# Adaptive-LayerNorm transformer block with causal attention, shared chunks and routed experts

A Trainium2 kernel in raw Bass, and a series of changes to it. Each change is traced through the code, then its result is given.

One block holds a program for each of the five engines, and semaphores alone order them. SP loads activations and weights and stores results, PE runs split-precision matmuls into named PSUM banks, ScalarE and VectorE evacuate those banks, and Pool computes LayerNorm scales, low halves and gathers. After a startup of modulation and LayerNorm, a loop over heads runs causal attention and accumulates into `acc`. The feed-forward part then adds the shared chunks listed in `BEFORE`, interleaves the expert loop with the chunks in `MOE_CHUNKS`, and adds the chunks in `AFTER` while `combine_beside` brings in the expert rows. Counts such as `down_done`, `down_out`, `routed` and `combined` carry data from one engine to the next.

## The inputs

The reference program's inputs, by name, type and shape:

~~~text
L0_attn_x: float32 [1, 2048, 512]
L0_attn_Q_w: float32 [16, 512, 128]
L0_attn_Q_b: float32 [16, 128]
L0_attn_K_w: float32 [16, 512, 128]
L0_attn_K_b: float32 [16, 128]
L0_attn_V_w: float32 [16, 512, 128]
L0_attn_V_b: float32 [16, 128]
L0_attn_O_w: float32 [16, 128, 512]
L0_attn_O_b: float32 [512]
L0_ffn_Wr: float32 [512, 64]
L0_ffn_router_bias: float32 [64]
L0_ffn_Wg: float32 [64, 512, 128]
L0_ffn_Wu: float32 [64, 512, 128]
L0_ffn_Wd: float32 [64, 128, 512]
L0_ffn_Sg: float32 [2, 512, 512]
L0_ffn_Su: float32 [2, 512, 512]
L0_ffn_Sd: float32 [2, 512, 512]
L0_c: float32 [1, 512]
L0_wmod: float32 [512, 3072]
~~~

## The kernel

This version passes the check below. Parts that the changes do not touch are left out, as marked.

~~~python
from contextlib import ExitStack
import numpy as np
import concourse.bass as bass
from concourse import mybir
F32 = mybir.dt.float32
F32R = mybir.dt.float32r
BF16 = mybir.dt.bfloat16
I32 = mybir.dt.int32
U32 = mybir.dt.uint32
ALU = mybir.AluOpType
ACT = mybir.ActivationFunctionType
AX_X = mybir.AxisListType.X
P = 128
class SbufMap:
    def __init__(self, nc, at):
        self.nc, self.at = nc, at
    def place(self, name, shape, dtype):
        size = int(np.prod(shape[1:])) * (2 if dtype == BF16 else 4)
        t = self.nc.alloc_sbuf_tensor_at(name, list(shape), dtype, offset=self.at)
        self.at += (size + 31) // 32 * 32
        return t
def adaln_block(nc, x, Q_w, Q_b, K_w, K_b, V_w, V_b, O_w, O_b, Wr, router_bias, Wg, Wu, Wd, Sg, Su, Sd,
                c_in, wmod, out):
    _, S, D = x.shape
    H, _, DH = Q_w.shape
    E, _, HE = Wg.shape
    NS, _, HS = Sg.shape
    TOPK = 4
    CAP = 128
    NT = S // P
    DC = D // P
    QB = S // 512
    TB = 4
    SC = NS * HS // P
    EPS = 1e-5
    SCALE = float(DH) ** -0.5
    MASKED = -1e5 / SCALE
    TRASH = E * CAP
    assert DH == P and HE == P and D == 512 and CAP == P
    n2_dram = nc.dram_tensor("n2_dram", [S, D], F32, kind="Internal").ap()
    table_dram = nc.dram_tensor("table_dram", [TRASH + S * TOPK, 1], I32, kind="Internal").ap()
    yb_dram = nc.dram_tensor("yb_dram", [E * CAP, D], F32, kind="Internal").ap()
    with ExitStack() as ctx:
        def sem(name):
            return ctx.enter_context(nc.semaphore(name))
        def bank(name):
            return ctx.enter_context(nc.psum_tensor(name, [P, 512], F32))
        STRIPS, GENS, PTS = 5, 2, 3
        AHEAD = PTS - 1
# ... lines 50 to 119 left out
        EX = 4
        GATHS = 4
# ... lines 122 to 235 left out
        NG = len(order)
        G = {u: n for n, u in enumerate(order)}
        HI = {u: n for n, u in enumerate([u for u in order if u[0] in "qkt"])}
        NHI = len(HI)
        G_PRE, HI_PRE = NG - G["q", 0, 0], NHI - HI["q", 0, 0]
        def nth(kind, j, t, h):
            return h * NG + (G_PRE + G[kind, j, t] + 1)
        def nth_hi(kind, j, h):
            return h * NHI + (HI_PRE + HI[kind, j, 0] + 1)
        def bank_of(kind, j, t):
            return gen[G[kind, j, t] % GENS]
        OUTS_END = NG * H + G_PRE
        LN2_STATS = {(1, 7): 0, (3, 13): 2}
        LN2_ROWS = {(2, 5): 0}
        LN2_CHUNKS = {(j, 8 + ch): (j - 2, ch) for j in (2, 3) for ch in range(DC)}
        CHUNK_SCALED, CHUNK_HI, CHUNK_LO = (3, 6), (3, 12), (3, 14)
        def ln2_bank(b, ch):
            return gen[ch % GENS] if b < 2 else strip[ch % 2]
        def ln2_tmp(b, ch):
            return h2_tmp[0 if b == 0 else ch % 2]
        def units(j):
            return TB * (j + 1)
        def strips_before(j):
            return sum(2 * units(i) for i in range(j))
        def turned_before(j):
            return sum(units(i) for i in range(j))
        NSTRIP, NTURN = strips_before(QB), turned_before(QB)
        assert NG % GENS == 0 and NSTRIP % STRIPS == 0
        def score_units(j):
            return [(t, ch, 512 if ch < j else (t + 1) * P) for t in range(TB) for ch in range(j + 1)]
        def first_col(j, kk):
            return max(0, kk - TB * j) * P
        MOE_CHUNKS = (4,)
        BEFORE = [(c, b) for c in range(MOE_CHUNKS[0]) for b in range(QB)]
        AFTER = [(c, b) for c in range(MOE_CHUNKS[-1] + 1, SC) for b in range(QB)]
        EU = E // (len(MOE_CHUNKS) * QB)
        UNIT_AFTER = (MOE_CHUNKS[-1] + 1) * QB
        COMBINE = {step: pair for pair, step in enumerate((1, 2, 3, 4, 6, 7, 8, 9))}
        GATE, UP, DOWN = range(3)
        GATE_UP, DOWNS = [(strip[3], strip[4])], [gen[1], pv]
        GATE_UP_AFTER, DOWNS_AFTER = GATE_UP + [(strip[2], gen[0])], DOWNS + strip[0:2]
        e_turn, e_gateup, e_out = gen[0], strip[0:2], strip[2]
        r_logitsT = (strip[2], gen[0])
        assert EU % EX == 0 and EU >= 2 * TB
        ROUTING = {2: [("scores", 0), ("best", 0)], 3: [("scores", 1), ("experts", 0)], 4: [("pick", 0), ("best", 1)],
                   5: [("place", 0)], 6: [("rows", 0), ("experts", 1)], 7: [("pick", 1)], 8: [("place", 1)],
                   9: [("rows", 1)]}
        block = ctx.enter_context(nc.Block())
        @block.sync
        def _(sp):
            sp.dma_start(c_col[:], c_in.rearrange("o (c p) -> p (o c)", p=P),
                         allow_slow_non_contiguous=True).then_inc(c_landed, 16)
            wm = wmod.rearrange("(c p) n -> p c n", p=P)
            xt = x.rearrange("o (t p) d -> p (o t) d", p=P)
            w_dram = [w.rearrange("h (c p) d -> h p c d", p=P) for w in (Q_w, K_w, V_w)]
            w_dram.append(O_w.rearrange("h p (c d) -> h p c d", d=P))
            def load_x(b):
                sp.dma_start(acc[:, TB * b:TB * b + TB, :], xt[:, TB * b:TB * b + TB, :]).then_inc(x_landed[b], 16)
            for n, bias in enumerate((Q_b, K_b, V_b)):
                sp.dma_start(bias_rows[H * n:H * n + H, :], bias).then_inc(rows_landed, 16)
            load_x(0)
            sp.dma_start(wmod_sb[:, :, 0:2 * D], wm[:, :, 0:2 * D]).then_inc(mod_landed[0], 16)
            load_x(1)
            sp.dma_start(wmod_sb[:, :, 2 * D:3 * D], wm[:, :, 2 * D:3 * D]).then_inc(mod_landed[1], 16)
            for n in range(3):
                sp.dma_start(raw[n][:], w_dram[n][0]).then_inc(raw_landed[n], 16)
            load_x(2)
            load_x(3)
            sp.dma_start(gob[:], O_b.partition_broadcast(P)).then_inc(ob_landed, 16)
            sp.wait_ge(mod_mm, 3)
            sp.dma_start(wmod_sb[:, :, 0:2 * D], wm[:, :, 3 * D:5 * D]).then_inc(mod_landed[2], 16)
            sp.wait_ge(mod_mm, 4)
            sp.dma_start(wmod_sb[:, :, 2 * D:3 * D], wm[:, :, 5 * D:6 * D]).then_inc(mod_landed[3], 16)
            sp.wait_ge(w_split, 3)
            sp.dma_start(raw[3][:], w_dram[3][0]).then_inc(raw_landed[3], 16)
            with sp.Fori(0, H - 1) as h:
                for n in range(4):
# ... lines 313 to 316 left out
            def store_n2(b):
                sp.wait_ge(ln_norm, NT + TB * b + TB)
                sp.dma_start(n2v[b], n2[:, b % 2]).then_inc(n2_stored[b % 2], 16)
            store_n2(0)
            def load_chunk(c):
                if c >= 1:
                    sp.wait_ge(sw_split, c)
                s, cols = c // (SC // NS), slice(c % (SC // NS) * P, c % (SC // NS) * P + P)
                for part, w in ((GATE, Sg), (UP, Su)):
                    sp.dma_start(s_raw[:, part, :].rearrange("p (c h) -> p c h", c=DC),
                                 w[s].rearrange("(c p) h -> p c h", p=P)[:, :, cols]).then_inc(sw_landed, 16)
                sp.dma_start(s_raw[:, DOWN, :], Sd[s][cols, :]).then_inc(sw_landed, 16)
# ... lines 329 to 344 left out
            def load_expert(i, e):
                for dst, src in ((wg_sb, wg_dram), (wu_sb, wu_dram)):
                    sp.dma_start(dst[:, i, :, :], src[bass.ds(e, 1)].rearrange("o p c h -> (o p) c h")
                                 ).then_inc(e_landed[i], 16)
                sp.dma_start(wd_sb[:, i, :], Wd[bass.ds(e, 1)].rearrange("o p d -> (o p) d")).then_inc(e_landed[i], 16)
            for i in range(EX):
                load_expert(i, i)
            for c in MOE_CHUNKS:
                load_chunk(c)
            sp.wait_ge(scattered, 16 * NT * TOPK)
            sp.dma_start(table[:], table_dram[0:TRASH, :].rearrange("(s e) o -> s (e o)", e=E)
                         ).then_inc(table_landed, 16)
            load_chunk(MOE_CHUNKS[-1] + 1)
            ybv = yb_dram.rearrange("(e s) d -> e s d", s=CAP)
            def store_yb(i, g):
                sp.wait_ge(yb_ready, g * EX + (EX + i + 1))
                sp.dma_start(ybv[bass.ds(g * EX + i, 1)].rearrange("o s d -> (o s) d"), yb[:, i, :]
                             ).then_inc(yb_stored[i], 16)
            with sp.Fori(0, E // EX - 1) as g:
                for i in range(EX):
                    sp.wait_ge(e_down, g * EX + (i + 1))
                    load_expert(i, g * EX + (EX + i))
                    store_yb(i, g)
            for i in range(EX):
                store_yb(i, E // EX - 1)
            for c in range(MOE_CHUNKS[-1] + 2, SC):
                load_chunk(c)
            ov = out.rearrange("o (t p) d -> (o t) p d", p=P)
            sp.wait_ge(combined, NT)
            with sp.Fori(0, NT) as t:
                sp.wait_ge(down_out, t + (NT * (SC - 1) + 1))
                sp.dma_start(ov[bass.ds(t, 1)].rearrange("o p d -> (o p) d"), acc[:, bass.ds(t, 1), :]
                             .rearrange("p o d -> p (o d)")).then_inc(out_stored, 16)
            sp.wait_ge(out_stored, 16 * NT)
        @block.gpsimd
        def _(pool):
            steps = [0]
            def link(ins):
                steps[0] += 1
                ins.then_inc(pool_step, 1)
                pool.wait_ge(pool_step, steps[0])
            def wait_alone(semaphore, value):
                pool.wait_ge(semaphore, value)
                pool.sem_inc(pool_waited, 1)
# ... lines 389 to 397 left out
            nc.gpsimd.memset(neghalf[:], -0.5).then_inc(consts, 1)
            def ln_scales(base, b):
                pool.wait_ge(ln_stats, base + TB * b + TB)
                tiles = slice(TB * b, TB * b + TB)
                link(nc.gpsimd.tensor_scalar(veps[:, tiles], meanvar[:, tiles, 1], EPS, None, ALU.add))
                nc.gpsimd.tensor_tensor(rstd[:, tiles], veps[:, tiles], neghalf[:, tiles], ALU.pow
                                        ).then_inc(ln_rstd, 1)
            pool.wait_ge(consts, 4)
            def ln_lo(b):
                for ch in range(DC):
                    pool.wait_ge(ln_mod, DC * b + ch + 1)
                    cols = slice(512 * b, 512 * b + 512)
                    nc.gpsimd.tensor_tensor(hT_lo[:, ch, cols], h_tmp[:, ch, :], hT_hi[:, ch, cols].bitcast(F32),
                                            ALU.subtract).then_inc(ln_split, 1)
            ln_scales(0, 0)
            pool.wait_ge(mod_out, 1)
            nc.gpsimd.tensor_copy(bias_now[:], biasT[:].rearrange("p (n h) -> p n h", n=3)[:, :, 0]
                                  ).then_inc(bias_ready, 1)
            ln_scales(0, 1)
            ln_lo(0)
            ln_scales(0, 2)
            ln_lo(1)
            ln_scales(0, 3)
            ln_lo(2)
            ln_lo(3)
            def split_lo(n, h):
                pool.wait_ge(w_hi, h * 4 + (n + 1))
                nc.gpsimd.tensor_tensor(w_lo_t[n][:], raw[n][:], w_hi_t[n][:].bitcast(F32), ALU.subtract
                                        ).then_inc(w_split, 1)
            def take_bias(h):
                src = biasT[:].rearrange("p (n h) -> p n h", n=3)[:, :, bass.ds(h, 1)].rearrange("p n o -> p (n o)")
                nc.gpsimd.tensor_copy(bias_now[:], src).then_inc(bias_ready, 1)
            def scale_wo(h):
                pool.wait_ge(raw_landed[3], h * 16 + 16)
                nc.gpsimd.tensor_tensor(raw[3][:].rearrange("p c d -> p (c d)"), raw[3][:].rearrange("p c d -> p (c d)"),
                                        ga_bc[:], ALU.mult).then_inc(wo_scaled, 1)
# ... lines 434 to 467 left out
            pool.wait_ge(table_landed, 16)
            pool.wait_ge(n2_stored[0], 32)
            pool.wait_ge(n2_stored[1], 32)
            with pool.Fori(0, E // EX) as g:
                for i in range(EX):
# ... lines 473 to 492 left out
        def _(act):
# ... lines 494 to 504 left out
            def split_hi(n):
                nc.scalar.activation(w_hi_t[n][:], raw[n][:], ACT.Copy).then_inc(w_hi, 1)
            def gen_hi_of(kind, j, h):
                act.wait_ge(gen_done, nth(kind, j, 0, h))
                src = bank_of(kind, j, 0)
                if kind == "q":
                    act.wait_ge(bias_ready, h + (2 if j == 0 else 1))
                    ins = nc.scalar.activation(qT_hi[:], src[:], ACT.Identity, bias=bias_now[:, 0:1])
                elif kind == "k":
# ... lines 514 to 519 left out
            def exp_rows(j, h):
                for t in range(TB):
                    act.wait_ge(row_logits, h * NT + (TB * j + t + 1))
                    w = (TB * j + t + 1) * P
                    row = probs[:, row_at[t]:row_at[t] + w]
                    nc.scalar.activation(row, row, ACT.Exp, bias=nbias[:, t:t + 1],
                                         accum_out=rsum[:, TB * j + t:TB * j + t + 1]).then_inc(row_probs, 1)
            def split_chunk_hi(c):
                act.wait_ge(sw_scaled, c + 1)
                if c >= 2:
                    act.wait_ge(down_done, NT * (c - 1))
                nc.scalar.activation(s_hi[c % 2][:], s_raw[:], ACT.Copy).then_inc(sw_hi, 1)
# ... lines 532 to 546 left out
            def ln2_mod(b, ch):
                n = NT + DC * b + ch
                act.wait_ge(ln_turned, n + 1)
                if n > NT:
                    act.wait_ge(ln_split, n if b == 0 else n - 1)
                src = ln2_bank(b, ch)
                nc.scalar.activation(h2T_hi[:, ch, 512 * b:512 * b + 512], src[:], ACT.Identity,
# ... lines 554 to 588 left out
            def shared_silu(n, buf, gate):
                act.wait_ge(gate_done, n + 1)
                nc.scalar.activation(sil_s[:, buf, :], gate[:], ACT.Silu).then_inc(silu_done, 1)
            def shared_hi(n, buf):
                act.wait_ge(hs_whole, n + 1)
                nc.scalar.activation(hs_hi[:, buf, :], sil_s[:, buf, :], ACT.Copy).then_inc(hs_hi_ready, 1)
            def router_beside(step):
                if step == 0:
                    act.wait_ge(wr_landed, 16)
# ... lines 598 to 608 left out
                if step in (2, 3):
                    tiles = slice(NT // 2 * (step - 2), NT // 2 * (step - 1))
                    act.wait_ge(r_shift, step - 1)
                    nc.scalar.activation(scores[:, tiles], prod[:, tiles], ACT.Exp).then_inc(r_exp, 1)
            def shared_units(pairs, gate_up, beside):
                for step, (c, b) in enumerate(pairs):
                    n = c * QB + b
                    shared_silu(n, n % 2, gate_up[n % len(gate_up)][0])
                    if b == 1 and c + 1 < SC:
                        split_chunk_hi(c + 1)
                    shared_hi(n, n % 2)
                    beside(step)
            shared_units(BEFORE, GATE_UP, router_beside)
            def expert_T(e, i):
                act.wait_ge(xb_turned, e + (EX + 1))
                for ch in range(DC):
                    ins = nc.scalar.activation(xbT[:, i % 2, P * ch:P * ch + P], e_turn[:, P * ch:P * ch + P],
                                               ACT.Identity, bias=modT[:, 3 * DC + ch:3 * DC + ch + 1],
                                               scale=scale_b[:, ch:ch + 1])
                ins.then_inc(xbT_ready, 1)
            def expert_silu(e, i):
                act.wait_ge(e_gu, e + 1)
                nc.scalar.activation(sil_e[:, i % 2, :], e_gateup[i % 2][:, 0:P], ACT.Silu).then_inc(e_silu, 1)
# ... lines 632 to 647 left out
        def _(dve):
            steps = [0]
            def link(ins):
                steps[0] += 1
                ins.then_inc(dve_step, 1)
                dve.wait_ge(dve_step, steps[0])
# ... lines 654 to 663 left out
            def ln_stat(base, b):
# ... lines 665 to 671 left out
                for t in range(TB * b, TB * b + TB):
                    nc.vector.bn_aggr(meanvar[:, t, :], stats[:, t, :]).then_inc(ln_stats, 1)
            def ln_normalise(base, b, dst):
                dve.wait_ge(ln_rstd, base // TB + b + 1)
                dve.wait_ge(ln_stats, base + TB * b + TB)
                if b >= 2:
                    dve.wait_ge(ln_turned, base + DC * (b - 2) + DC)
                for t in range(TB):
                    i = TB * b + t
                    nc.vector.tensor_scalar(dst[:, b % 2, t, :], acc[:, i, :], meanvar[:, i, 0:1], rstd[:, i:i + 1],
                                            ALU.subtract, ALU.mult).then_inc(ln_norm, 1)
            def columns(first, src):
                tmp = mod_tmp[:, 0, :].rearrange("p (c d) -> p c d", c=DC)
                link(nc.vector.tensor_tensor(tmp, src[:].rearrange("p (c d) -> p c d", c=DC),
                                             ident[:].unsqueeze(1).to_broadcast([P, DC, P]), ALU.mult))
                link(nc.vector.tensor_reduce(modT[:, first:first + DC], tmp, AX_X, ALU.add))
            def scale_of(first, dst):
                nc.vector.tensor_scalar(dst[:], modT[:, first:first + DC], 1.0, None, ALU.add).then_inc(mod_out, 1)
            def gate(src, dst):
                link(nc.vector.tensor_scalar(mod_tmp[:, 0, :], src, 0.0, 2.0, ALU.is_ge, ALU.mult))
                link(nc.vector.scalar_tensor_tensor(mod_tmp[:, 1, :], mod_tmp[:, 0, :], -1.0, src, ALU.add, ALU.mult))
                link(nc.vector.tensor_scalar(mod_tmp[:, 1, :], mod_tmp[:, 1, :], 0.25, None, ALU.max))
                link(nc.vector.scalar_tensor_tensor(dst[:], mod_tmp[:, 0, :], -1.0, mod_tmp[:, 1, :], ALU.add, ALU.mult))
            def gen_out_of(kind, j, t, h):
                src = bank_of(kind, j, t)
                if kind in "qkt":
                    dve.wait_ge(gen_hi, nth_hi(kind, j, h))
                else:
                    dve.wait_ge(gen_done, nth(kind, j, t, h))
                if kind == "q":
                    ins = nc.vector.scalar_tensor_tensor(qT_lo[:], src[:], bias_now[:, 0:1], qT_hi[:].bitcast(F32),
                                                         ALU.add, ALU.subtract)
                elif kind == "k":
                    cols = slice(512 * j, 512 * j + 512)
                    ins = nc.vector.scalar_tensor_tensor(kT_lo[:, cols], src[:], bias_now[:, 1:2],
                                                         kT_hi[:, cols].bitcast(F32), ALU.add, ALU.subtract)
                elif kind == "v":
                    ins = nc.vector.tensor_scalar(vT_f[:], src[:], bias_now[:, 2:3], None, ALU.add)
                elif kind == "t":
                    rows = slice(TB * j, TB * j + TB)
                    ins = nc.vector.tensor_tensor(v_lo[:, rows, :], src[:].rearrange("p (t d) -> p t d", t=TB),
                                                  v_hi[:, rows, :].bitcast(F32), ALU.subtract)
                else:
                    i = TB * j + t
                    if t == 0:
                        dve.wait_ge(rinv_ready, h * QB + (1 if j == QB - 1 else j + 2))
                        dve.wait_ge(resid, TB if j == QB - 1 else NT)
                    ins = nc.vector.scalar_tensor_tensor(acc[:, i, :], src[:], rinv[:, i:i + 1], acc[:, i, :],
                                                         ALU.mult, ALU.add)
                ins.then_inc(gen_out, 1)
            def scores_out(j, h):
                for n, (t, ch, w) in enumerate(score_units(j)):
# ... lines 724 to 726 left out
                    nc.vector.tensor_scalar(probs[:, at:at + w], strip[u % STRIPS][:, 0:w], SCALE, None, ALU.mult,
                                            ALU.max, accum_out=cmax[:, t, ch:ch + 1]).then_inc(strip_out, 1)
                    if ch == j:
                        dve.wait_ge(strip_out, h * NSTRIP + (STRIPS + u + 1))
                        nc.vector.tensor_reduce(nbias[:, t:t + 1], cmax[:, t, 0:j + 1], AX_X, ALU.max, negate=True
                                                ).then_inc(row_logits, 1)
            def ln2_rows(b):
                if b >= 2:
                    dve.wait_ge(n2_stored[b % 2], 16)
                ln_normalise(NT, b, n2)
            def ln2_lo(b, ch):
                dve.wait_ge(ln_mod, NT + DC * b + ch + 1)
                cols = slice(512 * b, 512 * b + 512)
                nc.vector.tensor_tensor(h2T_lo[:, ch, cols], ln2_tmp(b, ch)[:], h2T_hi[:, ch, cols].bitcast(F32),
                                        ALU.subtract).then_inc(ln_split, 1)
            def scale_chunk(c):
                dve.wait_ge(sw_landed, 48 * (c + 1))
                nc.vector.tensor_tensor(s_raw[:, DOWN, :], s_raw[:, DOWN, :], gb_bc[:], ALU.mult).then_inc(sw_scaled, 1)
            def split_chunk_lo(c):
                dve.wait_ge(sw_hi, c + 1)
                nc.vector.tensor_tensor(s_lo[c % 2][:], s_raw[:], s_hi[c % 2][:].bitcast(F32), ALU.subtract
                                        ).then_inc(sw_split, 1)
# ... lines 749 to 775 left out
            def head(h, last):
                for j in range(QB):
                    gen_out_of("t", j, 0, h)
                    scores_out(j, h)
                    if j < QB - 1 or not last:
                        for kind in "qkv":
                            gen_out_of(kind, (j + 1) % QB, 0, h)
                    else:
                        dve.wait_ge(gen_out, nth("t", j, 0, h) + GENS)
                        dve.sem_inc(gen_done, 3)
# ... lines 786 to 789 left out
            def split_lo(n):
                dve.wait_ge(w_hi, n + 1)
                nc.vector.tensor_tensor(w_lo_t[n][:], raw[n][:], w_hi_t[n][:].bitcast(F32), ALU.subtract
                                        ).then_inc(w_split, 1)
            def ln_stat_of(b):
                dve.wait_ge(x_landed[b], 16)
                ln_stat(0, b)
            dve.wait_ge(mod_mm, 1)
            nc.vector.tensor_copy(biasT[:], pv[:, 0:3 * H]).then_inc(mod_out, 1)
            ln_stat_of(0)
            ln_normalise(0, 0, n1)
            ln_stat_of(1)
            dve.wait_ge(mod_mm, 2)
            columns(0, gen[0])
            dve.wait_ge(mod_mm, 3)
            columns(DC, gen[1])
            scale_of(DC, scale_a)
            dve.wait_ge(mod_out, 2)
            dve.sem_inc(gen_out, GENS)
            ln_normalise(0, 1, n1)
            for n in range(3):
                split_lo(n)
            ln_stat_of(2)
            dve.wait_ge(mod_mm, 4)
            gate(strip[4][:], ga_bc)
            dve.sem_inc(mod_out, 1)
            ln_normalise(0, 2, n1)
            ln_stat_of(3)
            gen_out_of("q", 0, 0, -1)
            ln_normalise(0, 3, n1)
            dve.wait_ge(mod_mm, 5)
            columns(3 * DC, pv)
            dve.sem_inc(mod_out, 1)
            dve.wait_ge(mod_mm, 6)
            columns(4 * DC, strip[4])
            scale_of(4 * DC, scale_b)
            gen_out_of("k", 0, 0, -1)
            dve.wait_ge(ob_landed, 16)
            nc.vector.tensor_tensor(gob[:], ga_bc[:], gob[:], ALU.mult).then_inc(gob_ready, 1)
            dve.wait_ge(mod_mm, 7)
            gate(pv[:], gb_bc)
            gen_out_of("v", 0, 0, -1)
            dve.wait_ge(mod_out, 5)
            dve.wait_ge(gob_ready, 1)
# ... lines 834 to 845 left out
            for t in range(TB):
                dve.wait_ge(gen_done, OUTS_END + t + 1)
                i = NT - TB + t
                nc.vector.scalar_tensor_tensor(acc[:, i, :], gen[t % GENS][:], rinv[:, i:i + 1], acc[:, i, :],
                                               ALU.mult, ALU.add).then_inc(gen_out, 1)
            dve.wait_ge(gen_out, GENS + OUTS_END + TB)
            ln2_rows(2)
            ln_stat(NT, QB - 1)
            def shared_mult(n, buf, up):
                dve.wait_ge(up_done, n + 1)
                dve.wait_ge(silu_done, n + 1)
                nc.vector.tensor_tensor(sil_s[:, buf, :], up[:], sil_s[:, buf, :], ALU.mult).then_inc(hs_whole, 1)
            def shared_lo(n, buf):
                dve.wait_ge(hs_hi_ready, n + 1)
                nc.vector.tensor_tensor(hs_lo[:, buf, :], sil_s[:, buf, :], hs_hi[:, buf, :].bitcast(F32),
                                        ALU.subtract).then_inc(hs_split, 1)
            def shared_out(n, tile, t, downs):
                dve.wait_ge(down_done, n * TB + (t + 1))
                row = acc[:, tile:tile + 1, :] if isinstance(tile, int) else acc[:, bass.ds(tile, 1), :]
                row = row.rearrange("p o d -> p (o d)")
                nc.vector.tensor_tensor(row, downs[t % len(downs)][:], row, ALU.add).then_inc(down_out, 1)
            def shared_units(pairs, gate_up, downs, beside):
                for step, (c, b) in enumerate(pairs + [(None, None)]):
                    if step >= 1:
                        pc, pb = pairs[step - 1]
                        pn = pc * QB + pb
                        shared_outs = [(pn, pb * TB + t, t, downs) for t in range(TB)]
                        for args in shared_outs[0:2]:
                            shared_out(*args)
                    if c is not None:
                        n = c * QB + b
                        shared_mult(n, n % 2, gate_up[n % len(gate_up)][1])
                    if step >= 1:
                        for args in shared_outs[2:4]:
                            shared_out(*args)
                    if c is not None:
                        shared_lo(n, n % 2)
                        if b == 0 and c + 1 < SC:
                            scale_chunk(c + 1)
                        if b == 1 and c + 1 < SC:
                            split_chunk_lo(c + 1)
                    beside(step)
# ... lines 888 to 890 left out
            def tiles_of(s):
                return slice(half * s, half * s + half)
            def wide(t, s):
                return t[:, tiles_of(s)].unsqueeze(2).to_broadcast([P, half, E])
            def in_bank(s):
                return strip[s][:].rearrange("p (t e) -> p t e", e=E)
            def route_scores(s):
                m = tiles_of(s)
# ... lines 899 to 904 left out
            def route_best(s):
# ... lines 906 to 910 left out
                for t in range(half * s, half * s + half):
                    steps[0] += 1
                    nc.vector.max(vals[:, t, :], scores[:, t, :]).then_inc(dve_step, 1)
                dve.wait_ge(dve_step, steps[0])
            def route_experts(s):
# ... lines 916 to 936 left out
            def route_place(s):
                m = tiles_of(s)
                dve.wait_ge(pos_mm, s + 1)
                link(nc.vector.tensor_copy(pos[:, m], in_bank(s)))
                for k in range(TOPK):
                    link(nc.vector.tensor_tensor(prod[:, m], onehot[k][:, m], pos[:, m], ALU.mult))
                    link(nc.vector.tensor_reduce(pos_k[:, m, k], prod[:, m], AX_X, ALU.add))
            def route_rows(s):
# ... lines 945 to 955 left out
                nc.vector.tensor_copy(scat_u[:, m], t0[:, m]).then_inc(routed, 1)
            def ffn_beside(step):
                if step == 0:
                    dve.wait_ge(wr_hi_ready, 1)
                    nc.vector.tensor_tensor(wr_lo[:], wr_sb[:], wr_hi[:].bitcast(F32), ALU.subtract
                                            ).then_inc(wr_split, 1)
                    for ch in range(DC):
                        ln2_lo(2, ch)
                    ln2_rows(3)
                if step == 1:
                    for ch in range(DC):
                        ln2_lo(3, ch)
                for part, s in ROUTING.get(step, ()):
                    {"scores": route_scores, "best": route_best, "experts": route_experts, "pick": route_pick,
                     "place": route_place, "rows": route_rows}[part](s)
            shared_units(BEFORE, GATE_UP, DOWNS, ffn_beside)
            dve.wait_ge(n2_stored[0], 32)
            dve.wait_ge(n2_stored[1], 32)
            dve.sem_inc(xb_turned, EX)
            dve.sem_inc(yb_ready, EX)
            dve.sem_inc(gath_free, GATHS)
            for i in range(EX):
                dve.sem_inc(yb_stored[i], 16)
            def expert_mult(e, i):
                dve.wait_ge(e_silu, e + 1)
                nc.vector.tensor_tensor(hE[:, i % 2, :], e_gateup[i % 2][:, P:2 * P], sil_e[:, i % 2, :], ALU.mult
                                        ).then_inc(e_h, 1)
            def expert_out(e, i, uses):
                dve.wait_ge(e_down, e + 1)
                dve.wait_ge(yb_stored[i % EX], uses * 16 + 16)
                nc.vector.tensor_tensor(yb[:, i % EX, :], e_out[:], gb_bc[:], ALU.mult).then_inc(yb_ready, 1)
            for m, c in enumerate(MOE_CHUNKS):
                scale_chunk(c + 1)
                split_chunk_lo(c + 1)
                with dve.Fori(0, QB) as b:
                    first = b * EU + m * QB * EU
                    use = b * (EU // EX) + m * QB * (EU // EX)
                    n = b + c * QB
                    for i in range(EU):
                        expert_mult(first + i, i)
                        if i == 0:
                            shared_mult(n, 0, GATE_UP[0][1])
                        if i == 2:
                            shared_lo(n, 0)
                        if i >= 1:
                            expert_out(first + (i - 1), i - 1, use + (i - 1) // EX)
                        if i >= EU - TB + 1:
                            t = i - (EU - TB + 1)
# ... lines 1004 to 1006 left out
            def combine_beside(step):
                if step not in COMBINE:
                    return
                pair = (2 * COMBINE[step], 2 * COMBINE[step] + 1)
                dve.wait_ge(down_out, TB * (UNIT_AFTER + step))
                for k in range(TOPK):
                    for t in pair:
# ... lines 1014 to 1026 left out
        def _(pe):
            def matmul3(o, a_hi, a_lo, b_hi, b_lo, start, stop):
                nc.tensor.matmul(o, a_hi, b_hi, start=start, stop=False)
                nc.tensor.matmul(o, a_hi, b_lo, start=False, stop=False)
                return nc.tensor.matmul(o, a_lo, b_hi, start=False, stop=stop)
            def mod_rows(o, part):
                for ch in range(DC):
                    last = nc.tensor.matmul(o[:], sc_bc[:, ch, :], wmod_sb[:, ch, part * D:part * D + D],
                                            start=ch == 0, stop=ch == DC - 1)
                last.then_inc(mod_mm, 1)
# ... lines 1037 to 1058 left out
            def out_project(t, o):
                last = matmul3(o[:], at_hi[:, P * t:P * t + P], at_lo[:, P * t:P * t + P],
                               w_hi_t[3][:].rearrange("p c d -> p (c d)"), w_lo_t[3][:].rearrange("p c d -> p (c d)"),
                               True, True)
                last.then_inc(gen_done, 1)
            def outs_of(j, t, h):
                if t == 0:
                    pe.wait_ge(attn_split, h * QB + (1 if j == QB - 1 else j + 2))
                    if j < QB - 1:
                        pe.wait_ge(w_split, h * 4 + 4)
                pe.wait_ge(gen_out, nth("o", j, t, h))
                out_project(t, bank_of("o", j, t))
            def turn_values(j, h):
                pe.wait_ge(gen_out, nth("t", j, 0, h))
                pe.wait_ge(gen_out, nth("v", j, 0, h - 1 if j == 0 else h) + GENS)
                o = bank_of("t", j, 0)
                for t in range(TB):
                    last = nc.tensor.transpose(o[:, P * t:P * t + P], vT_f[:, P * t:P * t + P], ident[:])
                last.then_inc(gen_done, 1)
            def score(j, h):
                pe.wait_ge(gen_out, nth("k", j, 0, h - 1 if j == 0 else h) + GENS)
                for n, (t, ch, w) in enumerate(score_units(j)):
                    u = strips_before(j) + n
# ... lines 1082 to 1143 left out
            pe.wait_ge(c_step, 5)
            pe.wait_ge(mod_landed[0], 16)
            mod_rows(gen[0], 0)
            mod_rows(gen[1], 1)
            ln_turn(0)
            pe.wait_ge(mod_landed[1], 16)
            mod_rows(strip[4], 2)
            ln_turn(1)
            pe.wait_ge(mod_landed[2], 16)
            pe.wait_ge(mod_out, 1)
            mod_rows(pv, 0)
# ... lines 1155 to 1159 left out
            ln_turn(3)
            pe.wait_ge(mod_landed[3], 16)
            pe.wait_ge(mod_out, 4)
            mod_rows(pv, 2)
# ... lines 1164 to 1194 left out
            def places(s):
                pe.wait_ge(picked_ready, s + 1)
                mine = slice(half * s, half * s + half)
                last = nc.tensor.matmul(strip[s][:], tri_bf[:], picked[:, mine, :].rearrange("p t e -> p (t e)"),
                                        start=True, stop=True)
                for j in range(half * s + half - 1):
                    first = max(j + 1, half * s)
                    n = half * s + half - first
                    last = nc.tensor.matmul(strip[s][:, E * (first - half * s):512]
                                            .rearrange("p (t e) -> p t e", e=E), ones_bf[:],
                                            picked[:, j:j + 1, :].to_broadcast([P, n, E]), start=False,
                                            stop=True, skip_group_check=True)
                last.then_inc(pos_mm, 1)
            def gate_or_up(o, part, c, b):
                cols = slice(512 * b, 512 * b + 512) if isinstance(b, int) else bass.ds(b * 512, 512)
                for ch in range(DC):
                    w = slice(P * ch, P * ch + P)
                    last = matmul3(o[:], s_hi[c % 2][:, part, w], s_lo[c % 2][:, part, w],
                                   h2T_hi[:, ch, cols], h2T_lo[:, ch, cols], ch == 0, ch == DC - 1)
                return last
            def shared_down(n, c, t, buf, downs):
                if t == 0:
                    pe.wait_ge(hs_split, n + 1)
                tok = slice(P * t, P * t + P)
                matmul3(downs[t % len(downs)][:], hs_hi[:, buf, tok], hs_lo[:, buf, tok], s_hi[c % 2][:, DOWN, :],
                        s_lo[c % 2][:, DOWN, :], True, True).then_inc(down_done, 1)
            def shared_units(pairs, gate_up, downs, beside):
                def down(n, c, t):
                    uses = n * TB + t
                    if uses >= len(downs):
                        pe.wait_ge(down_out, uses - len(downs) + 1)
                    shared_down(n, c, t, n % 2, downs)
                for step, (c, b) in enumerate(pairs + [(None, None)]):
                    if c is not None:
                        n = c * QB + b
                        gate, up = gate_up[n % len(gate_up)]
                        if b == 0:
                            pe.wait_ge(sw_split, c + 1)
                        if c == 0:
                            pe.wait_ge(ln_split, NT + DC * (b + 1))
                        if n >= len(gate_up):
                            pe.wait_ge(silu_done, n - len(gate_up) + 1)
                        gate_or_up(gate, GATE, c, b).then_inc(gate_done, 1)
                    if step >= 1:
                        last_c, last_b = pairs[step - 1]
                        for t in range(2):
                            down(last_c * QB + last_b, last_c, t)
                    if c is not None:
                        if n >= len(gate_up):
                            pe.wait_ge(hs_whole, n - len(gate_up) + 1)
                        gate_or_up(up, UP, c, b).then_inc(up_done, 1)
                    if step >= 1:
                        for t in range(2, TB):
                            down(last_c * QB + last_b, last_c, t)
                    beside(step)
            def router_beside(step):
                if step in (0, 1):
                    for ch in range(DC):
# ... lines 1253 to 1259 left out
                    logits(2)
                    logits(3)
                if step == 3:
                    turn_logits(2)
                    turn_logits(3)
                for part, s in ROUTING.get(step, ()):
                    if part == "pick":
                        places(s)
            pe.wait_ge(gen_out, GENS + OUTS_END + TB)
            shared_units(BEFORE, GATE_UP, DOWNS, router_beside)
            def expert_turn(e, i, uses):
                pe.wait_ge(xb_landed[i % EX], uses * 16 + 16)
                pe.wait_ge(xbT_ready, e + 1)
                for ch in range(DC):
                    last = nc.tensor.transpose(e_turn[:, P * ch:P * ch + P], xb[:, i % EX, P * ch:P * ch + P], ident[:])
                last.then_inc(xb_turned, 1)
            def expert_gate_up(e, i, uses):
                pe.wait_ge(xbT_ready, e + 2)
                pe.wait_ge(e_landed[i % EX], uses * 48 + 48)
                for n, w in enumerate((wg_sb, wu_sb)):
                    for c in range(DC):
                        last = nc.tensor.matmul(e_gateup[i % 2][:, P * n:P * n + P], w[:, i % EX, c, :],
                                                xbT[:, i % 2, P * c:P * c + P], start=c == 0, stop=c == DC - 1)
                last.then_inc(e_gu, 1)
            def expert_down(e, i):
                pe.wait_ge(e_h, e + 1)
                pe.wait_ge(yb_ready, e + EX)
                nc.tensor.matmul(e_out[:], hE[:, i % 2, :], wd_sb[:, i % EX, :], start=True, stop=True
                                 ).then_inc(e_down, 1)
            pe.wait_ge(pos_mm, 2)
            pe.wait_ge(routed, 2)
            for m, c in enumerate(MOE_CHUNKS):
                pe.wait_ge(sw_split, c + 1)
                with pe.Fori(0, QB) as b:
                    first = b * EU + m * QB * EU
                    use = b * (EU // EX) + m * QB * (EU // EX)
                    n = b + c * QB
                    expert_turn(first, 0, use)
                    pe.wait_ge(silu_done, n)
                    gate_or_up(GATE_UP[0][0], GATE, c, b).then_inc(gate_done, 1)
                    for i in range(EU):
                        if i + 1 < EU:
                            expert_turn(first + (i + 1), i + 1, use + (i + 1) // EX)
                        expert_gate_up(first + i, i, use + i // EX)
                        if i == 0:
                            pe.wait_ge(hs_whole, n)
                            gate_or_up(GATE_UP[0][1], UP, c, b).then_inc(up_done, 1)
                        if i >= 1:
                            expert_down(first + (i - 1), i - 1)
                        if i >= EU - TB:
                            t = i - (EU - TB)
                            pe.wait_ge(down_out, n * TB + (t + 1 - len(DOWNS)))
                            shared_down(n, c, t, 0, DOWNS)
                    expert_down(first + (EU - 1), EU - 1)
            pe.wait_ge(yb_ready, EX + E)
            shared_units(AFTER, GATE_UP_AFTER, DOWNS_AFTER, lambda step: None)
_INS = ["L0_attn_x", "L0_attn_Q_w", "L0_attn_Q_b", "L0_attn_K_w", "L0_attn_K_b", "L0_attn_V_w", "L0_attn_V_b",
        "L0_attn_O_w", "L0_attn_O_b", "L0_ffn_Wr", "L0_ffn_router_bias", "L0_ffn_Wg", "L0_ffn_Wu", "L0_ffn_Wd",
        "L0_ffn_Sg", "L0_ffn_Su", "L0_ffn_Sd", "L0_c", "L0_wmod"]
def kernel(**inputs):
# ... lines 1320 to 1323 left out
    for name in _INS:
        arr = np.ascontiguousarray(inputs[name])
        arrays[f"in_{name}"] = arr
        args.append(nc.dram_tensor(f"in_{name}", arr.shape, mybir.dt.from_np(arr.dtype), kind="ExternalInput").ap())
    shape = inputs["L0_attn_x"].shape
    args.append(nc.dram_tensor("out_y", shape, F32, kind="ExternalOutput").ap())
# ... lines 1330 to 1333 left out
~~~

## The check

Each version is built for the chip and then run in the instruction-level simulator with its race detector on. The run must end, and the outputs must be finite and agree with the reference within bounds. A version can fail by a data race (a PSUM bank conflict among them), a semaphore race, a deadlock, NaN or inf, wrong values, a read of memory that it has not written, or a refusal by the build. The simulator fills memory that was never written with NaN and refuses most reads of bytes that still belong to an earlier tile.

## Change 1, to the kernel above

~~~diff
--- before.py
+++ after.py
@@ -370,8 +370,8 @@
             for c in range(MOE_CHUNKS[-1] + 2, SC):
                 load_chunk(c)
             ov = out.rearrange("o (t p) d -> (o t) p d", p=P)
-            sp.wait_ge(combined, NT)
             with sp.Fori(0, NT) as t:
+                sp.wait_ge(combined, t + 1)
                 sp.wait_ge(down_out, t + (NT * (SC - 1) + 1))
                 sp.dma_start(ov[bass.ds(t, 1)].rearrange("o p d -> (o p) d"), acc[:, bass.ds(t, 1), :]
                              .rearrange("p o d -> p (o d)")).then_inc(out_stored, 16)
~~~

The output store on the sync queue no longer waits once for `combined` to reach `NT`; inside its loop it waits for `t + 1` before storing tile `t`. Two things are to be checked: whether `combined` reaches `t + 1` only after tiles 0 to `t` of `acc` hold all their expert rows, and whether no write to tile `t` of `acc` can follow the loop's `combined` and `down_out` waits.

`COMBINE` places eight pairs, tiles 0 and 1 up to 14 and 15, on steps 1 to 4 and 6 to 9, so `NT` is 16 and `QB` is 4. The old wait needed `combined` to reach 16, so every `t + 1` is reached and step 9 exists. `AFTER` holds whole chunks of four units, hence at least twelve units. DVE's last-chunk `shared_out` calls fill the last four steps: step 9 or later for tiles 0 to 3, step 12 or later for tiles 12 to 15. Each pair's combine stands at least three steps ahead of them. The Trainium skill's PSUM page calls VectorE's queue strict FIFO, so the `down_out` wait beside the new line already covers tile t's expert rows.

Each unit raises `down_out` by 4 and each chunk by 16. The count `t + (NT * (SC - 1) + 1)` is therefore the add of tile t in chunk `SC - 1`. No chunk follows it, and the tile's combine lies before it. DVE may still write later tiles, which are other bytes of `acc`, so each DMA reads a finished tile.

Verdict: it passes the check.

Result: the version passed the check.

## Change 2, to the kernel above

~~~diff
--- before.py
+++ after.py
@@ -265,14 +265,15 @@
             return [(t, ch, 512 if ch < j else (t + 1) * P) for t in range(TB) for ch in range(j + 1)]
         def first_col(j, kk):
             return max(0, kk - TB * j) * P
-        MOE_CHUNKS = (4,)
+        MOE_CHUNKS = (4, 5)
         BEFORE = [(c, b) for c in range(MOE_CHUNKS[0]) for b in range(QB)]
         AFTER = [(c, b) for c in range(MOE_CHUNKS[-1] + 1, SC) for b in range(QB)]
         EU = E // (len(MOE_CHUNKS) * QB)
         UNIT_AFTER = (MOE_CHUNKS[-1] + 1) * QB
-        COMBINE = {step: pair for pair, step in enumerate((1, 2, 3, 4, 6, 7, 8, 9))}
+        COMBINE = {step: pair for pair, step in enumerate(range(1, NT // 2 + 1))}
         GATE, UP, DOWN = range(3)
         GATE_UP, DOWNS = [(strip[3], strip[4])], [gen[1], pv]
+        DOWNS_BEFORE = DOWNS + [strip[2], gen[0]]
         GATE_UP_AFTER, DOWNS_AFTER = GATE_UP + [(strip[2], gen[0])], DOWNS + strip[0:2]
         e_turn, e_gateup, e_out = gen[0], strip[0:2], strip[2]
         r_logitsT = (strip[2], gen[0])
@@ -293,13 +294,13 @@
                 sp.dma_start(acc[:, TB * b:TB * b + TB, :], xt[:, TB * b:TB * b + TB, :]).then_inc(x_landed[b], 16)
             for n, bias in enumerate((Q_b, K_b, V_b)):
                 sp.dma_start(bias_rows[H * n:H * n + H, :], bias).then_inc(rows_landed, 16)
+            sp.dma_start(wmod_sb[:, :, 0:2 * D], wm[:, :, 0:2 * D]).then_inc(mod_landed[0], 16)
             load_x(0)
-            sp.dma_start(wmod_sb[:, :, 0:2 * D], wm[:, :, 0:2 * D]).then_inc(mod_landed[0], 16)
             load_x(1)
-            sp.dma_start(wmod_sb[:, :, 2 * D:3 * D], wm[:, :, 2 * D:3 * D]).then_inc(mod_landed[1], 16)
             for n in range(3):
                 sp.dma_start(raw[n][:], w_dram[n][0]).then_inc(raw_landed[n], 16)
             load_x(2)
+            sp.dma_start(wmod_sb[:, :, 2 * D:3 * D], wm[:, :, 2 * D:3 * D]).then_inc(mod_landed[1], 16)
             load_x(3)
             sp.dma_start(gob[:], O_b.partition_broadcast(P)).then_inc(ob_landed, 16)
             sp.wait_ge(mod_mm, 3)
@@ -414,10 +415,10 @@
             nc.gpsimd.tensor_copy(bias_now[:], biasT[:].rearrange("p (n h) -> p n h", n=3)[:, :, 0]
                                   ).then_inc(bias_ready, 1)
             ln_scales(0, 1)
+            ln_scales(0, 2)
             ln_lo(0)
-            ln_scales(0, 2)
+            ln_scales(0, 3)
             ln_lo(1)
-            ln_scales(0, 3)
             ln_lo(2)
             ln_lo(3)
             def split_lo(n, h):
@@ -797,8 +798,8 @@
             dve.wait_ge(mod_mm, 1)
             nc.vector.tensor_copy(biasT[:], pv[:, 0:3 * H]).then_inc(mod_out, 1)
             ln_stat_of(0)
+            ln_stat_of(1)
             ln_normalise(0, 0, n1)
-            ln_stat_of(1)
             dve.wait_ge(mod_mm, 2)
             columns(0, gen[0])
             dve.wait_ge(mod_mm, 3)
@@ -806,17 +807,17 @@
             scale_of(DC, scale_a)
             dve.wait_ge(mod_out, 2)
             dve.sem_inc(gen_out, GENS)
+            ln_stat_of(2)
             ln_normalise(0, 1, n1)
+            ln_normalise(0, 2, n1)
             for n in range(3):
                 split_lo(n)
-            ln_stat_of(2)
+            ln_stat_of(3)
+            ln_normalise(0, 3, n1)
+            gen_out_of("q", 0, 0, -1)
             dve.wait_ge(mod_mm, 4)
             gate(strip[4][:], ga_bc)
             dve.sem_inc(mod_out, 1)
-            ln_normalise(0, 2, n1)
-            ln_stat_of(3)
-            gen_out_of("q", 0, 0, -1)
-            ln_normalise(0, 3, n1)
             dve.wait_ge(mod_mm, 5)
             columns(3 * DC, pv)
             dve.sem_inc(mod_out, 1)
@@ -869,7 +870,7 @@
                     if step >= 1:
                         pc, pb = pairs[step - 1]
                         pn = pc * QB + pb
-                        shared_outs = [(pn, pb * TB + t, t, downs) for t in range(TB)]
+                        shared_outs = [(pn, pb * TB + t, t, downs if pn >= QB else DOWNS) for t in range(TB)]
                         for args in shared_outs[0:2]:
                             shared_out(*args)
                     if c is not None:
@@ -968,14 +969,14 @@
                 for part, s in ROUTING.get(step, ()):
                     {"scores": route_scores, "best": route_best, "experts": route_experts, "pick": route_pick,
                      "place": route_place, "rows": route_rows}[part](s)
-            shared_units(BEFORE, GATE_UP, DOWNS, ffn_beside)
-            dve.wait_ge(n2_stored[0], 32)
-            dve.wait_ge(n2_stored[1], 32)
             dve.sem_inc(xb_turned, EX)
             dve.sem_inc(yb_ready, EX)
             dve.sem_inc(gath_free, GATHS)
             for i in range(EX):
                 dve.sem_inc(yb_stored[i], 16)
+            shared_units(BEFORE, GATE_UP, DOWNS_BEFORE, ffn_beside)
+            dve.wait_ge(n2_stored[0], 32)
+            dve.wait_ge(n2_stored[1], 32)
             def expert_mult(e, i):
                 dve.wait_ge(e_silu, e + 1)
                 nc.vector.tensor_tensor(hE[:, i % 2, :], e_gateup[i % 2][:, P:2 * P], sil_e[:, i % 2, :], ALU.mult
@@ -1219,11 +1220,14 @@
                 matmul3(downs[t % len(downs)][:], hs_hi[:, buf, tok], hs_lo[:, buf, tok], s_hi[c % 2][:, DOWN, :],
                         s_lo[c % 2][:, DOWN, :], True, True).then_inc(down_done, 1)
             def shared_units(pairs, gate_up, downs, beside):
+                first = pairs[0][0] * QB
                 def down(n, c, t):
+                    banks = downs if n >= QB else DOWNS
                     uses = n * TB + t
-                    if uses >= len(downs):
-                        pe.wait_ge(down_out, uses - len(downs) + 1)
-                    shared_down(n, c, t, n % 2, downs)
+                    if uses >= len(DOWNS):
+                        lag = len(banks) if n > max(first, QB) else len(DOWNS)
+                        pe.wait_ge(down_out, uses - lag + 1)
+                    shared_down(n, c, t, n % 2, banks)
                 for step, (c, b) in enumerate(pairs + [(None, None)]):
                     if c is not None:
                         n = c * QB + b
@@ -1266,7 +1270,7 @@
                     if part == "pick":
                         places(s)
             pe.wait_ge(gen_out, GENS + OUTS_END + TB)
-            shared_units(BEFORE, GATE_UP, DOWNS, router_beside)
+            shared_units(BEFORE, GATE_UP, DOWNS_BEFORE, router_beside)
             def expert_turn(e, i, uses):
                 pe.wait_ge(xb_landed[i % EX], uses * 16 + 16)
                 pe.wait_ge(xbT_ready, e + 1)
~~~

The change spreads the experts over two shared chunks, gives later `BEFORE` units four down banks, raises several semaphores earlier and reorders the startup. Two things are to be checked: whether the last `shared_out` reads of `gen[0]` and `strip[2]` are ordered before `expert_turn` and `expert_down` write them, and whether the reordered startup waits on `ln_rstd`, `ln_turned`, `gen_hi` and `mod_out` form no cycle.

`DOWNS_BEFORE` is `DOWNS + [strip[2], gen[0]]`, so the last `BEFORE` unit, 15, puts tile 2 in `strip[2]` and tile 3 in `gen[0]`. Their `shared_out` reads are numbers 63 and 64 on `down_out`, both in DVE's step 16. PE's last wait there is 63 - 4 + 1 = 60. It then waits for its own `pos_mm`, for `routed` 2 (DVE step 9) and `sw_split` 5 (step 13), and enters `expert_turn`. The `xb_turned` seed, once behind step 16, now precedes all the units.

`strip[2]` holds: `expert_down` waits for `e_h` 1, which `expert_mult` raises behind read 64 on VectorE's FIFO queue. `gen[0]` does not. `down_done` 64 releases DVE's read of it while PE goes on to transpose into the same bank. The Trainium skill's PSUM page says such accesses are not arbitrated and return wrong data.

In the startup, `ln_stat_of(2)` and `ln_stat_of(3)` each stand ahead of the `ln_normalise` whose `ln_rstd` needs them, and `ln_turned` 4 and 8 belong to blocks normalised earlier. The fault is the unordered `gen[0]`.

Verdict: it fails with a data race.

Result: the version failed with a data race.

~~~text
PsumBankConflict: PSUM bank conflict (core 0): DVE READ(gen0) and the earlier PE WRITE(gen0) both use PSUM bank 5, partitions 0-31, and nothing orders them: the earlier instruction is PE instruction #10433 and engine DVE is only synchronized with PE instructions through #10429. Two engines may not access one 2048-byte PSUM bank within the same 32-partition quadrant at the same time, reads included and whether or not their bytes overlap (here partitions 0-127 on PE and 0-127 on DVE): the bank is one single-ported RAM per partition and the hardware does not arbitrate. On trn2 the NEFF runs to completion and NRT reports TRAINIUM_NC_ERROR_TYPE_PSUM_COLLISION (NRT_EXEC_COMPLETED_WITH_ERR, code 1004), a colliding read can return corrupted data and a colliding Activation or DVE write is mostly dropped; measured for every pairing of a PE write, an Activation read or write and a DVE read or write in one block, clean across quadrants and across banks. Order the two with a semaphore wait, or put them on different banks. (neuron-cc's scheduler fences such pairs, in a pass concourse does not run; Tile serializes the accesses to each PSUM bank.)
[cut]
~~~

## Change 3, to the kernel above

This one passes the check and is taken as given; a later change starts from it.

~~~diff
--- before.py
+++ after.py
@@ -265,14 +265,15 @@
             return [(t, ch, 512 if ch < j else (t + 1) * P) for t in range(TB) for ch in range(j + 1)]
         def first_col(j, kk):
             return max(0, kk - TB * j) * P
-        MOE_CHUNKS = (4,)
+        MOE_CHUNKS = (4, 5)
         BEFORE = [(c, b) for c in range(MOE_CHUNKS[0]) for b in range(QB)]
         AFTER = [(c, b) for c in range(MOE_CHUNKS[-1] + 1, SC) for b in range(QB)]
         EU = E // (len(MOE_CHUNKS) * QB)
         UNIT_AFTER = (MOE_CHUNKS[-1] + 1) * QB
-        COMBINE = {step: pair for pair, step in enumerate((1, 2, 3, 4, 6, 7, 8, 9))}
+        COMBINE = {step: pair for pair, step in enumerate(range(1, NT // 2 + 1))}
         GATE, UP, DOWN = range(3)
         GATE_UP, DOWNS = [(strip[3], strip[4])], [gen[1], pv]
+        DOWNS_BEFORE = DOWNS + [gen[0], strip[2]]
         GATE_UP_AFTER, DOWNS_AFTER = GATE_UP + [(strip[2], gen[0])], DOWNS + strip[0:2]
         e_turn, e_gateup, e_out = gen[0], strip[0:2], strip[2]
         r_logitsT = (strip[2], gen[0])
@@ -293,13 +294,13 @@
                 sp.dma_start(acc[:, TB * b:TB * b + TB, :], xt[:, TB * b:TB * b + TB, :]).then_inc(x_landed[b], 16)
             for n, bias in enumerate((Q_b, K_b, V_b)):
                 sp.dma_start(bias_rows[H * n:H * n + H, :], bias).then_inc(rows_landed, 16)
+            sp.dma_start(wmod_sb[:, :, 0:2 * D], wm[:, :, 0:2 * D]).then_inc(mod_landed[0], 16)
             load_x(0)
-            sp.dma_start(wmod_sb[:, :, 0:2 * D], wm[:, :, 0:2 * D]).then_inc(mod_landed[0], 16)
             load_x(1)
-            sp.dma_start(wmod_sb[:, :, 2 * D:3 * D], wm[:, :, 2 * D:3 * D]).then_inc(mod_landed[1], 16)
             for n in range(3):
                 sp.dma_start(raw[n][:], w_dram[n][0]).then_inc(raw_landed[n], 16)
             load_x(2)
+            sp.dma_start(wmod_sb[:, :, 2 * D:3 * D], wm[:, :, 2 * D:3 * D]).then_inc(mod_landed[1], 16)
             load_x(3)
             sp.dma_start(gob[:], O_b.partition_broadcast(P)).then_inc(ob_landed, 16)
             sp.wait_ge(mod_mm, 3)
@@ -806,17 +807,17 @@
             scale_of(DC, scale_a)
             dve.wait_ge(mod_out, 2)
             dve.sem_inc(gen_out, GENS)
+            ln_stat_of(2)
             ln_normalise(0, 1, n1)
+            ln_normalise(0, 2, n1)
             for n in range(3):
                 split_lo(n)
-            ln_stat_of(2)
+            ln_stat_of(3)
+            ln_normalise(0, 3, n1)
+            gen_out_of("q", 0, 0, -1)
             dve.wait_ge(mod_mm, 4)
             gate(strip[4][:], ga_bc)
             dve.sem_inc(mod_out, 1)
-            ln_normalise(0, 2, n1)
-            ln_stat_of(3)
-            gen_out_of("q", 0, 0, -1)
-            ln_normalise(0, 3, n1)
             dve.wait_ge(mod_mm, 5)
             columns(3 * DC, pv)
             dve.sem_inc(mod_out, 1)
@@ -869,7 +870,7 @@
                     if step >= 1:
                         pc, pb = pairs[step - 1]
                         pn = pc * QB + pb
-                        shared_outs = [(pn, pb * TB + t, t, downs) for t in range(TB)]
+                        shared_outs = [(pn, pb * TB + t, t, downs if pn >= QB else DOWNS) for t in range(TB)]
                         for args in shared_outs[0:2]:
                             shared_out(*args)
                     if c is not None:
@@ -968,14 +969,14 @@
                 for part, s in ROUTING.get(step, ()):
                     {"scores": route_scores, "best": route_best, "experts": route_experts, "pick": route_pick,
                      "place": route_place, "rows": route_rows}[part](s)
-            shared_units(BEFORE, GATE_UP, DOWNS, ffn_beside)
-            dve.wait_ge(n2_stored[0], 32)
-            dve.wait_ge(n2_stored[1], 32)
             dve.sem_inc(xb_turned, EX)
             dve.sem_inc(yb_ready, EX)
             dve.sem_inc(gath_free, GATHS)
             for i in range(EX):
                 dve.sem_inc(yb_stored[i], 16)
+            shared_units(BEFORE, GATE_UP, DOWNS_BEFORE, ffn_beside)
+            dve.wait_ge(n2_stored[0], 32)
+            dve.wait_ge(n2_stored[1], 32)
             def expert_mult(e, i):
                 dve.wait_ge(e_silu, e + 1)
                 nc.vector.tensor_tensor(hE[:, i % 2, :], e_gateup[i % 2][:, P:2 * P], sil_e[:, i % 2, :], ALU.mult
@@ -1219,11 +1220,14 @@
                 matmul3(downs[t % len(downs)][:], hs_hi[:, buf, tok], hs_lo[:, buf, tok], s_hi[c % 2][:, DOWN, :],
                         s_lo[c % 2][:, DOWN, :], True, True).then_inc(down_done, 1)
             def shared_units(pairs, gate_up, downs, beside):
+                first = pairs[0][0] * QB
                 def down(n, c, t):
+                    banks = downs if n >= QB else DOWNS
                     uses = n * TB + t
-                    if uses >= len(downs):
-                        pe.wait_ge(down_out, uses - len(downs) + 1)
-                    shared_down(n, c, t, n % 2, downs)
+                    if uses >= len(DOWNS):
+                        lag = len(banks) if n > max(first, QB) else len(DOWNS)
+                        pe.wait_ge(down_out, uses - lag + 1)
+                    shared_down(n, c, t, n % 2, banks)
                 for step, (c, b) in enumerate(pairs + [(None, None)]):
                     if c is not None:
                         n = c * QB + b
@@ -1266,7 +1270,7 @@
                     if part == "pick":
                         places(s)
             pe.wait_ge(gen_out, GENS + OUTS_END + TB)
-            shared_units(BEFORE, GATE_UP, DOWNS, router_beside)
+            shared_units(BEFORE, GATE_UP, DOWNS_BEFORE, router_beside)
             def expert_turn(e, i, uses):
                 pe.wait_ge(xb_landed[i % EX], uses * 16 + 16)
                 pe.wait_ge(xbT_ready, e + 1)
@@ -1286,8 +1290,8 @@
                 pe.wait_ge(yb_ready, e + EX)
                 nc.tensor.matmul(e_out[:], hE[:, i % 2, :], wd_sb[:, i % EX, :], start=True, stop=True
                                  ).then_inc(e_down, 1)
-            pe.wait_ge(pos_mm, 2)
             pe.wait_ge(routed, 2)
+            pe.wait_ge(down_out, TB * QB * MOE_CHUNKS[0] - 1)
             for m, c in enumerate(MOE_CHUNKS):
                 pe.wait_ge(sw_split, c + 1)
                 with pe.Fori(0, QB) as b:
~~~

## Change 4, to the kernel above

~~~diff
--- before.py
+++ after.py
@@ -270,9 +270,10 @@
         AFTER = [(c, b) for c in range(MOE_CHUNKS[-1] + 1, SC) for b in range(QB)]
         EU = E // (len(MOE_CHUNKS) * QB)
         UNIT_AFTER = (MOE_CHUNKS[-1] + 1) * QB
-        COMBINE = {step: pair for pair, step in enumerate((1, 2, 3, 4, 6, 7, 8, 9))}
+        COMBINE = {step: pair for pair, step in enumerate(range(1, NT // 2 + 1))}
         GATE, UP, DOWN = range(3)
         GATE_UP, DOWNS = [(strip[3], strip[4])], [gen[1], pv]
+        DOWNS_BEFORE = DOWNS + [strip[2], gen[0]]
         GATE_UP_AFTER, DOWNS_AFTER = GATE_UP + [(strip[2], gen[0])], DOWNS + strip[0:2]
         e_turn, e_gateup, e_out = gen[0], strip[0:2], strip[2]
         r_logitsT = (strip[2], gen[0])
~~~

The change puts the eight combine pairs on steps 1 to 8 without the gap at step 5, and defines a bank list `DOWNS_BEFORE`. Two things are to be checked: whether every pair's gathered rows and `down_out` count are awaited at its new step in `combine_beside`, and whether PE and DVE still name the same bank for each shared down.

`COMBINE` still yields pairs 0 to 7 in order; pairs 4 to 7 move from steps 6 to 9 to steps 5 to 8. `combine_beside` is unedited and takes its tiles from `pair`, so DVE issues the same combines in the same order, and a wait on a semaphore holds DVE whichever step it stands in. The `down_out` wait does follow the step. `UNIT_AFTER` is 20, so step 5 asks for 4 * 25 = 100, and DVE has issued the adds of units 0 to 24 by then; steps 6 to 8 ask for 104, 108 and 112 likewise. The expert rows in `yb_dram` need nothing from these steps: PE enters `AFTER` after `yb_ready` `EX + E`, and SP's last `store_yb` calls precede the remaining chunk loads. All eight steps exist, since step 9 existed, so `combined` still reaches `NT`.

`DOWNS_BEFORE` only names a list; no call takes it. In `BEFORE` both engines receive `DOWNS` and index `downs[t % len(downs)]`, and `DOWNS_AFTER` is unedited. A down and its read therefore keep one bank.

Verdict: it passes the check.

Result: the version passed the check.

## Change 5, on top of change 3

~~~diff
--- before.py
+++ after.py
@@ -265,7 +265,7 @@
             return [(t, ch, 512 if ch < j else (t + 1) * P) for t in range(TB) for ch in range(j + 1)]
         def first_col(j, kk):
             return max(0, kk - TB * j) * P
-        MOE_CHUNKS = (4, 5)
+        MOE_CHUNKS = (4,)
         BEFORE = [(c, b) for c in range(MOE_CHUNKS[0]) for b in range(QB)]
         AFTER = [(c, b) for c in range(MOE_CHUNKS[-1] + 1, SC) for b in range(QB)]
         EU = E // (len(MOE_CHUNKS) * QB)
@@ -415,10 +415,10 @@
             nc.gpsimd.tensor_copy(bias_now[:], biasT[:].rearrange("p (n h) -> p n h", n=3)[:, :, 0]
                                   ).then_inc(bias_ready, 1)
             ln_scales(0, 1)
+            ln_scales(0, 2)
             ln_lo(0)
-            ln_scales(0, 2)
+            ln_scales(0, 3)
             ln_lo(1)
-            ln_scales(0, 3)
             ln_lo(2)
             ln_lo(3)
             def split_lo(n, h):
@@ -798,8 +798,8 @@
             dve.wait_ge(mod_mm, 1)
             nc.vector.tensor_copy(biasT[:], pv[:, 0:3 * H]).then_inc(mod_out, 1)
             ln_stat_of(0)
+            ln_stat_of(1)
             ln_normalise(0, 0, n1)
-            ln_stat_of(1)
             dve.wait_ge(mod_mm, 2)
             columns(0, gen[0])
             dve.wait_ge(mod_mm, 3)
~~~

The change returns `MOE_CHUNKS` to one chunk, moves Pool's `ln_scales` for blocks 2 and 3 ahead of `ln_lo` calls, and moves `ln_stat_of(1)` before the first `ln_normalise`. Two things are to be checked: whether the new Pool and DVE orders form no cycle over `ln_stats`, `ln_rstd` and `ln_split`, and whether `EU`, `AFTER`, `COMBINE` and the `down_out` threshold agree with one chunk.

Pool's `ln_scales(0, 2)` needs `ln_stats` 12. DVE's `ln_stat_of(2)` stands behind `ln_rstd` 1, `mod_mm` 3 and `mod_out` 2; PE raises `mod_mm` 3 ahead of `ln_turn(0)`, so none of these asks for `ln_split`. `ln_lo(0)` follows. `ln_scales(0, 3)` needs `ln_stats` 16, behind `ln_rstd` 3, `ln_turned` 4 and `w_hi` 3. Block 0's turns precede the `ln_mod` 5 that `ln_lo(1)` awaits. In the original kernel `ln_lo(1)` already stood behind the three `split_lo` calls through `ln_stats` 12, so `w_hi` 3 cannot need it. `ln_stat_of(1)` waits for `x_landed[1]`, whose load SP issues without a wait. No circle forms.

A 512-column bank holds eight tiles of `E`, so `E` is 64 and `EU` is 64 / 4 = 16; four trips cover all experts. `UNIT_AFTER` is 20 and `AFTER` starts at chunk 5, which gives it four steps more than in the version it starts from, so steps 1 to 8 all run. `MOE_CHUNKS[0]` stays 4 and the threshold stays 63, unit 15's read of `gen[0]`. Unit 20's first down waits for 80 - 2 + 1 = 79, the last read of `gen[1]`.

Verdict: it passes the check.

Result: the version passed the check.
